# A change to a kernel

A Trainium2 kernel in Tile for eight cores. Each change is traced through the code before it is run; then its result is given, and at the end why.

## The inputs

From the reference program:

~~~python
kernel_name = 'mk_seq_postln_d1_jaxref_r4_25c299'
_drawn_inputs = setup_float32
def setup_float32(seed: int=0):
    np.random.seed(seed)
    _w = jnp.asarray
    def _L0_attn_setup():
        import jax, jax.numpy as jnp
        import numpy as np
        EPS = 1.1920929e-07
        NUM_HEADS = 16
        SOFTCAP = 50.0
        def rms_norm(x):
            return x * jax.lax.rsqrt(jnp.mean(x * x, axis=-1, keepdims=True) + EPS)
        key = jax.random.key(0)
        ks = jax.random.split(key, 5)
        B, S, D = (2, 512, 256)
        x = jax.random.normal(ks[0], (B, S, D), dtype=jnp.float32)
        w_q = jax.random.normal(ks[1], (D, D), dtype=jnp.float32) * 0.02
        w_k = jax.random.normal(ks[2], (D, D), dtype=jnp.float32) * 0.02
        w_v = jax.random.normal(ks[3], (D, D), dtype=jnp.float32) * 0.02
        w_o = jax.random.normal(ks[4], (D, D), dtype=jnp.float32) * 0.02
        return {'x': x, 'w_q': w_q, 'w_k': w_k, 'w_v': w_v, 'w_o': w_o}
    _L0_attn_in = _L0_attn_setup()
    def _L0_ffn_setup():
        import jax, jax.numpy as jnp
        import numpy as np
        EMB = 256
        FF = 4 * EMB
        def _ternary(w):
            scale = jnp.maximum(jnp.mean(jnp.abs(w)), 1e-08)
            w_t = jnp.clip(jnp.round(w / scale), -1.0, 1.0)
            return w + jax.lax.stop_gradient(w_t - w)
        key = jax.random.key(0)
        kx, k1, k2, kb1, kb2 = jax.random.split(key, 5)
        x = jax.random.normal(kx, (4, 512, EMB), dtype=jnp.float32)
        lim1 = 1.0 / np.sqrt(EMB)
        lim2 = 1.0 / np.sqrt(FF)
        W1 = jax.random.uniform(k1, (FF, EMB), jnp.float32, -lim1, lim1)
        b1 = jax.random.uniform(kb1, (FF,), jnp.float32, -lim1, lim1)
        W2 = jax.random.uniform(k2, (EMB, FF), jnp.float32, -lim2, lim2)
        b2 = jax.random.uniform(kb2, (EMB,), jnp.float32, -lim2, lim2)
        return {'x': x, 'W1': W1, 'b1': b1, 'W2': W2, 'b2': b2}
    _L0_ffn_in = _L0_ffn_setup()
    _d = {'L0_attn_x': _L0_attn_in['x'], 'L0_attn_w_q': _L0_attn_in['w_q'], 'L0_attn_w_k': _L0_attn_in['w_k'], 'L0_attn_w_v': _L0_attn_in['w_v'], 'L0_attn_w_o': _L0_attn_in['w_o'], 'L0_ffn_W1': _L0_ffn_in['W1'], 'L0_ffn_b1': _L0_ffn_in['b1'], 'L0_ffn_W2': _L0_ffn_in['W2'], 'L0_ffn_b2': _L0_ffn_in['b2']}
    _x0 = _d['L0_attn_x']
    _d['L0_attn_x'] = jax.random.normal(jax.random.fold_in(jax.random.key(0), 1), (4, 1024, 256), dtype=_x0.dtype)
    del _x0
    return _d
def setup_float32(seed=0):
    import zlib
    import numpy as np
    out = dict(_drawn_inputs(seed))
    spreads = {}
    factors = {'L0_attn_w_q': 5.643,
     'L0_attn_w_k': 5.554,
     'L0_attn_w_v': 4.208,
     'L0_attn_w_o': 4.227,
     'L0_ffn_b1': 23.418,
     'L0_ffn_b2': 64.0}
    for name, (base, spread) in spreads.items():
        noise = np.random.default_rng([zlib.crc32(name.encode()), seed]).standard_normal(out[name].shape)
        drawn = base * np.exp(spread * noise) if base else spread * noise
        out[name] = jnp.asarray(drawn.astype(out[name].dtype))
    for name, factor in factors.items():
        out[name] = (out[name] * factor).astype(out[name].dtype)
    return out
def setup_inputs():
    return {k: jnp.asarray(v).astype(jnp.bfloat16) for k, v in setup_float32(0).items()}
~~~

## The kernel

This version passes the check below.

~~~python
import numpy as np
import ml_dtypes
import concourse.bass as bass
import concourse.tile as tile
from concourse import mybir
from concourse.libnrt import logical_to_physical_core_id, PhysicalAddress
from concourse.replica_groups import get_dma_mask_from_physical
BF = mybir.dt.bfloat16
F32 = mybir.dt.float32
F16 = mybir.dt.float16
ALU = mybir.AluOpType
ACT = mybir.ActivationFunctionType
AX = mybir.AxisListType
S = 1024
D = 256
NQ = 512
EPS_RMS = 1.1920929e-07
EPS_LN = 1e-5
CAP = 50.0
SHIFT = 4.0
FF = 1024
ORDER = (3, 2, 1, 0)
def input_shard_spec():
    return {"L0_attn_x": (("core_a", "core_b"), None, None)}
def _consts():
    p = np.arange(128)
    b16 = (p[:, None] // 16 == p[None, :] // 16) / 16.0
    sel = np.zeros((4, 128, 128))
    for j in range(4):
        for i in range(16):
            for e in range(2):
                sel[e, 32 * j + i, 32 * j + 16 * e + i] = 1
                sel[2 + e, 32 * j + 16 + i, 32 * j + 16 * e + i] = 1
    i = np.arange(32)
    seen = [np.concatenate([2 * i[None, :] + r >= (p % 64)[:, None]] + 2 * [64 + 2 * i[None, :] + r >= p[:, None]], axis=1)
            for r in range(2)]
    par = np.zeros((128, 2))
    par[:, 0] = (p // 16) % 2 == 0
    par[:, 1] = (p // 16) % 2 == 1
    b = np.concatenate([b16, *seen, sel[0], sel[1], sel[2], sel[3]], axis=1)
    return b.astype(ml_dtypes.bfloat16), par.astype(np.float32)
def _plan(t):
    full = []
    for c in range(t):
        for j in range(4):
            bank = []
            for i in range(4):
                e, kb = divmod(4 * c + i, 2 * t)
                bank.append((e, kb, 0, 128, 0, 128 * i, 0, 128))
            full.append((j, bank))
    diag = []
    for j in range(4):
        bank = [(e, 2 * t, 0, 128, 0, 64 * e, 64, 64) for e in range(2)]
        for u in range(2):
            at, q = 128 + 96 * u, 64 * u
            for e in range(2):
                bank.append((e, 2 * t + u, 0, 64, 64 * e, at, q, 32))
                bank.append((e, 2 * t + u, 0, 128, 0, at + 32 + 32 * e, q + 32, 32))
        diag.append((j, bank))
    size = 2 if t < 2 else 3
    groups = [(512, full[i:i + size]) for i in range(0, len(full), size)]
    return groups + [(320, diag[0:2]), (320, diag[2:4])]
def kernel(tc, ins, outs):
    nc = tc.nc
    x = ins["L0_attn_x"]
    out = outs[0]
    pid = nc.partition_id()
    par_r = pid % 2
    cb, cp = _consts()
    cb_d = nc.inline_tensor(cb, name="const_b")
    cp_d = nc.inline_tensor(cp, name="const_p")
    from contextlib import ExitStack
    with ExitStack() as ctx, tc.manual_schedule():
        cst = ctx.enter_context(tc.sbuf_pool(name="cst", bufs=1))
        big = ctx.enter_context(tc.sbuf_pool(name="big", bufs=1))
        wk = ctx.enter_context(tc.sbuf_pool(name="wk", bufs=2))
        ident_t = cst.tile([128, 128], BF, name="ident_t")
        warm = cst.tile([128, 512], BF, name="warm")
        eps_r = cst.tile([128, 1], F32, name="eps_r")
        shift = cst.tile([128, 1], F32, name="shift")
        mhalf = cst.tile([128, 1], F32, name="mhalf")
        junk = cst.tile([128, 1], F32, name="junk")
        nc.gpsimd.memset(eps_r[:], EPS_RMS)
        nc.vector.memset(warm[:], 0.0)
        nc.gpsimd.memset(ident_t[:], 1.0)
        nc.gpsimd.affine_select(out=ident_t[:], in_=ident_t[:], pattern=[[-1, 128]], compare_op=ALU.is_equal,
                                fill=0.0, base=0, channel_multiplier=1)
        ident = ident_t[:]
        c_b = cst.tile([128, 832], BF, name="c_b")
        c_p = cst.tile([128, 2], F32, name="c_p")
        b16 = c_b[:, 0:128]
        xb = big.tile([128, 8, D], BF, name="xb")
        xv = x[0].rearrange("(k p) d -> p k d", p=128)
        wq = big.tile([128, 2, D], BF, name="wq")
        wkk = big.tile([128, 2, D], BF, name="wkk")
        wv = big.tile([128, 2, D], BF, name="wv")
        wo = big.tile([128, 2, D], BF, name="wo")
        w1 = big.tile([128, 8, D], BF, name="w1")
        w2 = big.tile([128, 2, FF], BF, name="w2")
        xq = big.tile([128, 4, D], BF, name="xq")
        nc.sync.dma_start(out=xb[:, 0:4, :], in_=xv[:, 0:4, :])
        nc.scalar.dma_start(out=wkk[:], in_=ins["L0_attn_w_k"].rearrange("(t p) d -> p t d", p=128))
        nc.sync.dma_start(out=xb[:, 4:8, :], in_=xv[:, 4:8, :])
        nc.scalar.dma_start(out=wq[:], in_=ins["L0_attn_w_q"].rearrange("(t p) d -> p t d", p=128))
        nc.sync.dma_start(out=c_b[:], in_=cb_d[:])
        nc.sync.dma_start(out=c_p[:], in_=cp_d[:])
        nc.sync.dma_start(out=wv[:], in_=ins["L0_attn_w_v"].rearrange("(t p) d -> p t d", p=128))
        nc.sync.dma_start(out=xq[:].unsqueeze(2), in_=x[0].rearrange("(t p two) d -> p t two d", p=128, two=2)[:, :, bass.ds(par_r, 1), :])
        nc.sync.dma_start(out=wo[:], in_=ins["L0_attn_w_o"].rearrange("(t p) d -> p t d", p=128))
        nc.sync.dma_start(out=w1[:], in_=ins["L0_ffn_W1"].rearrange("(t p) d -> p t d", p=128))
        nc.sync.dma_start(out=w2[:], in_=ins["L0_ffn_W2"].rearrange("(t p) f -> p t f", p=128))
        nc.scalar.activation(out=junk[:], in_=eps_r[:], func=ACT.Abs_reciprocal_sqrt)
        b1 = cst.tile([128, FF], BF, name="b1")
        b2 = cst.tile([128, D], BF, name="b2")
        ones_f = cst.tile([128, 128], F32, name="ones_f")
        ones_r = cst.tile([128, 256], BF, name="ones_r")
        vaug = big.tile([128, 8, 16, 32], BF, name="vaug")
        vlow = big.tile([128, 8, 16, 32], BF, name="vlow")
        nc.gpsimd.memset(shift[:], -SHIFT)
        nc.gpsimd.memset(mhalf[:], -0.5)
        nc.gpsimd.memset(vaug[:, :, :, 16:32], 1.0)
        nc.gpsimd.memset(b1[:], 0.0)
        nc.gpsimd.memset(b2[:], 0.0)
        nc.gpsimd.memset(ones_f[:], 1.0)
        nc.gpsimd.memset(ones_r[:], 1.0)
        nc.sync.dma_start(out=b1[0:1, :], in_=ins["L0_ffn_b1"].rearrange("(o f) -> o f", o=1))
        nc.sync.dma_start(out=b2[0:1, :], in_=ins["L0_ffn_b2"].rearrange("(o f) -> o f", o=1))
        recv = [big.tile([128, 8, D], BF, name=f"recv{t}") for t in range(4)]
        nc.gpsimd.memset(vlow[:], 0.0)
        nc.gpsimd.memset(recv[0][:], 0.0)
        cc = ctx.enter_context(tc.collective(
            replica_groups=[list(range(8))], shared_outs=[r[:] for r in recv], sems=4))
        xT = big.tile([128, 2, S], BF, name="xT")
        wqT = big.tile([128, 2, D], BF, name="wqT")
        wkT = big.tile([128, 2, D], BF, name="wkT")
        wvT = big.tile([128, 2, D], BF, name="wvT")
        woT = big.tile([128, 2, D], BF, name="woT")
        kT = big.tile([128, 2, S], BF, name="kT")
        qx = [big.tile([128, 2, NQ], BF, name=f"qx{e}") for e in range(2)]
        msk = cst.tile([128, 96], BF, name="msk")
        with tc.psum_pool(name="pro", bufs=1) as pro, tc.sbuf_pool(name="prow", bufs=3) as prow:
            def bank(dt, cols, tag="bank", bufs=6):
                return pro.tile([128, cols], dt, name=tag, tag=tag, bufs=bufs)
            def transpose_w(w, wT, tag="bank", bufs=6):
                ps = bank(BF, 1024, tag, bufs)
                for t in range(2):
                    for kt in range(2):
                        nc.tensor.transpose(ps[:, kt * 256 + t * 128: kt * 256 + t * 128 + 128],
                                            w[:, t, kt * 128:(kt + 1) * 128], ident)
                nc.vector.tensor_copy(out=wT[:], in_=ps[:, 0:512].rearrange("p (k d) -> p k d", k=2))
            def transpose_x(half):
                ps = bank(BF, 1024)
                for kt in range(2):
                    for bk in range(4):
                        nc.tensor.transpose(ps[:, kt * 512 + bk * 128:kt * 512 + (bk + 1) * 128],
                                            xb[:, half * 4 + bk, kt * 128:(kt + 1) * 128], ident)
                nc.vector.tensor_copy(out=xT[:, 0, half * 512:(half + 1) * 512], in_=ps[:, 0:512])
                if half == 0:
                    nc.scalar.copy(out=xT[:, 1, half * 512:(half + 1) * 512], in_=ps[:, 512:1024])
                else:
                    nc.vector.tensor_copy(out=xT[:, 1, half * 512:(half + 1) * 512], in_=ps[:, 512:1024])
            wps = bank(F32, 512)
            for _ in range(7):
                nc.tensor.matmul(wps[:], warm[:, 0:128], warm[:], start=True, stop=True)
            transpose_w(wkk, wkT)
            transpose_x(0)
            xTq = xT[:].rearrange("p k (i two) -> p k i two", two=2)
            def project(u):
                kind, T, half = u["kind"], u["T"], u["half"]
                ps = u["ps"] = bank(F32, 512, u["tag"], u["bufs"])
                for kt in range(2):
                    if kind == "k":
                        rhs = xT[:, kt, half * 512:(half + 1) * 512]
                        w = wkT
                    else:
                        rhs = xTq[:, kt, :, bass.ds(par_r, 1)].rearrange("p i o -> p (i o)")
                        w = wqT
                    nc.tensor.matmul(ps[:], w[:, kt, T * 128:(T + 1) * 128], rhs, start=kt == 0, stop=kt == 1)
                sq = u["sq"] = prow.tile([128, 512], BF, name="sq")
                nc.scalar.activation(out=sq[:], in_=ps[:], func=ACT.Square)
            def norm(u):
                kind, T, half, ps = u["kind"], u["T"], u["half"], u["ps"]
                ms = bank(F32, 512, u["tag"], u["bufs"])
                nc.tensor.matmul(ms[:], b16, u["sq"][:], start=True, stop=True)
                rs = prow.tile([128, 512], F32, name="rs")
                nc.scalar.activation(out=rs[:], in_=ms[:], func=ACT.Abs_reciprocal_sqrt, bias=eps_r[:])
                if kind == "k":
                    nc.vector.tensor_tensor(out=kT[:, T, half * 512:(half + 1) * 512], in0=ps[:], in1=rs[:], op=ALU.mult)
                else:
                    for e in range(2):
                        nc.vector.scalar_tensor_tensor(out=qx[e][:, T, :], in0=ps[:], scalar=c_p[:, e:e + 1],
                                                       in1=rs[:], op0=ALU.mult, op1=ALU.mult)
            units = [dict(kind=k, T=T, half=h, tag="bank", bufs=6) for T in range(2) for k, h in (("k", 0), ("k", 1), ("q", 0))]
            units[-1].update(tag="late", bufs=2)
            project(units[0])
            transpose_x(1)
            transpose_w(wq, wqT)
            nc.vector.tensor_copy(
                out=msk[:].unsqueeze(1),
                in_=c_b[:, 128:320].rearrange("p (two i) -> p two i", two=2)[:, bass.ds(par_r, 1), :])
            for i in range(1, 6):
                project(units[i])
                norm(units[i - 1])
                if i == 4:
                    transpose_w(wv, wvT)
            norm(units[5])
        psum = ctx.enter_context(tc.psum_pool(name="ps", bufs=1, reuse_waits="tile"))
        nc.scalar.activation(out=junk[:], in_=eps_r[:], func=ACT.Tanh)
        w1T = big.tile([128, 2, FF], BF, name="w1T")
        w2T = big.tile([128, 8, D], BF, name="w2T")
        def values(kb2):
            ps = psum.tile([128, 512], F32, name="v", tag="m" if kb2 % 2 == 0 else "acc")
            for u in range(2):
                kb = kb2 * 2 + u
                for kt in range(2):
                    nc.tensor.matmul(ps[:, u * 256:(u + 1) * 256], xT[:, kt, kb * 128:(kb + 1) * 128],
                                     wvT[:, kt, :], start=kt == 0, stop=kt == 1)
            nc.vector.tensor_copy(out=vaug[:, kb2 * 2:kb2 * 2 + 2, :, 0:16],
                                  in_=ps[:].rearrange("p (u h i) -> p u h i", u=2, h=16))
        def wo_weights():
            ps = psum.tile([128, 1024], BF, name="m", tag="m")
            for t in range(2):
                for kt in range(2):
                    nc.tensor.transpose(ps[:, kt * 256 + t * 128: kt * 256 + t * 128 + 128],
                                        wo[:, t, kt * 128:(kt + 1) * 128], ident)
            nc.vector.tensor_copy(out=woT[:], in_=ps[:, 0:512].rearrange("p (k d) -> p k d", k=2))
        def ternary(w, nm):
            flat = w[:].rearrange("p a b -> p (a b)")
            sums = cst.tile([128, 4], F32, name=f"sum{nm}")
            tot = cst.tile([128, 1], F32, name=f"tot{nm}")
            thr = cst.tile([128, 3], F32, name=f"thr{nm}")
            tn = big.tile([128, 2048], BF, name=f"tn{nm}")
            def absolute(pc):
                nc.vector.tensor_reduce(out=sums[:, pc:pc + 1], in_=flat[:, pc * 512:(pc + 1) * 512], axis=AX.X, op=ALU.add,
                                        apply_absolute_value=True)
            def total():
                nc.vector.tensor_reduce(out=tot[:], in_=sums[:], axis=AX.X, op=ALU.add)
            def threshold():
                pt = psum.tile([128, 512], F32, name="m", tag="m")
                nc.tensor.matmul(pt[:, 0:1], ones_f[:], tot[:], start=True, stop=True)
                nc.vector.tensor_scalar(out=thr[:, 0:1], in0=pt[:, 0:1], scalar1=1.0 / (FF * D), scalar2=1e-8, op0=ALU.mult, op1=ALU.max)
                nc.vector.tensor_scalar(out=thr[:, 1:2], in0=thr[:, 0:1], scalar1=0.5, scalar2=None, op0=ALU.mult)
                nc.vector.tensor_scalar(out=thr[:, 2:3], in0=thr[:, 0:1], scalar1=-0.5, scalar2=None, op0=ALU.mult)
            def cut(pc):
                sl = slice(pc * 512, (pc + 1) * 512)
                neg = wk.tile([128, 512], BF, name="neg")
                nc.vector.tensor_scalar(out=neg[:], in0=flat[:, sl], scalar1=thr[:, 2:3], scalar2=None, op0=ALU.is_lt)
                nc.vector.scalar_tensor_tensor(out=tn[:, sl], in0=flat[:, sl], scalar=thr[:, 1:2], in1=neg[:],
                                               op0=ALU.is_gt, op1=ALU.subtract)
            return tn, [lambda: (absolute(0), absolute(1)), lambda: (absolute(2), absolute(3), total()), threshold,
                        lambda: (cut(0), cut(1)), lambda: (cut(2), cut(3))]
        def w1_transpose(t1, kt):
            t1v = t1[:].rearrange("p (t d) -> p t d", t=8)
            ps = psum.tile([128, 1024], BF, name="m", tag="m")
            for ft in range(8):
                nc.tensor.transpose(ps[:, ft * 128:(ft + 1) * 128], t1v[:, ft, kt * 128:(kt + 1) * 128], ident)
            nc.vector.tensor_copy(out=w1T[:, kt, :], in_=ps[:])
        def w2_transpose(t2, f4):
            t2v = t2[:].rearrange("p (t f) -> p t f", t=2)
            ps = psum.tile([128, 1024], BF, name="m", tag="m")
            for u in range(4):
                for ot in range(2):
                    nc.tensor.transpose(ps[:, u * 256 + ot * 128:u * 256 + ot * 128 + 128],
                                        t2v[:, ot, (f4 * 4 + u) * 128:(f4 * 4 + u + 1) * 128], ident)
            nc.vector.tensor_copy(out=w2T[:, f4 * 4:(f4 + 1) * 4, :], in_=ps[:].rearrange("p (u d) -> p u d", u=4))
        selv = c_b[:, 320:832].rearrange("p (s m) -> p s m", s=4)
        class Tile:
            pass
        def make_tile(t):
            c = Tile()
            c.t = t
            c.plan = _plan(t)
            c.acc = [None, None]
            c.evs = [None, None]
            c.total = sum(len(bank) for _, g in c.plan for _, bank in g)
            c.left = [c.total, c.total]
            c.seen = set()
            c.yT = wk.tile([128, 2, 128], BF, name="yT", bufs=4)
            c.zT = wk.tile([128, 2, 128], BF, name="zT", bufs=4)
            c.h = wk.tile([128, 8, 128], F32, name="h", bufs=3) if t else None
            c.hT = wk.tile([128, 8, 128], BF, name="hT", bufs=4)
            return c
        class Pair:
            pass
        def scores(pr):
            pr.sc = []
            for c, T, cols, grp in pr.items:
                sc = psum.tile([128, 3, 512], F32, name="sc", tag="sc", bufs=2)
                for i in range(len(grp[0][1])):
                    for b, (j, bank) in enumerate(grp):
                        e, kb, k0, kn, p0, col, q0, w = bank[i]
                        q0 += 128 * c.t
                        nc.tensor.matmul(sc[p0:p0 + kn, b, col:col + w],
                                         kT[32 * j:32 * j + 32, T, kb * 128 + k0:kb * 128 + k0 + kn],
                                         qx[e][32 * j:32 * j + 32, T, q0:q0 + w], start=True, stop=True)
                pr.sc.append(sc)
        def tanhs(pr):
            pr.th = wk.tile([128, 3072], F16, name="th", bufs=3)
            at = 0
            pr.spans = []
            for (c, T, cols, grp), sc in zip(pr.items, pr.sc):
                n = cols * len(grp)
                nc.scalar.activation(out=pr.th[:, at:at + n].rearrange("p (b w) -> p b w", w=cols),
                                     in_=sc[:, 0:len(grp), 0:cols], func=ACT.Tanh, scale=1.0 / (4.0 * CAP))
                pr.spans.append(at)
                at += n
            pr.size = at
        def exps(pr):
            pr.pt = wk.tile([128, 3072], BF, name="pt", bufs=3)
            nc.scalar.activation(out=pr.pt[:, 0:pr.size], in_=pr.th[:, 0:pr.size], func=ACT.Exp, scale=CAP, bias=shift[:])
        def masks(pr):
            for (c, T, cols, grp), at in zip(pr.items, pr.spans):
                if cols == 320:
                    view = pr.pt[:, at:at + cols * len(grp)].rearrange("p (b w) -> p b w", w=cols)
                    v = view[:, :, 128:320].rearrange("p b (u w) -> p b u w", u=2)
                    nc.vector.tensor_tensor(out=v, in0=v, op=ALU.mult,
                                            in1=msk[:].unsqueeze(1).unsqueeze(1).to_broadcast([128, len(grp), 2, 96]))
        def pv(pr):
            for (c, T, cols, grp), at in zip(pr.items, pr.spans):
                view = pr.pt[:, at:at + cols * len(grp)].rearrange("p (b w) -> p b w", w=cols)
                if c.acc[T] is None:
                    c.acc[T] = psum.tile([128, 2, 256], F32, name="acc", tag="acc")
                acc = c.acc[T]
                for i in range(len(grp[0][1])):
                    for b, (j, bank) in enumerate(grp):
                        e, kb, k0, kn, p0, col, q0, w = bank[i]
                        h = 8 * T + 2 * j + e
                        c.left[T] -= 1
                        first = (T, j) not in c.seen
                        c.seen.add((T, j))
                        val = vlow if kn == 64 else vaug
                        nc.tensor.matmul(acc[32 * j:32 * j + 32, e, q0:q0 + w], val[:, kb, h, :],
                                         view[:, b, col:col + w], start=first, stop=c.left[T] < 4,
                                         skip_group_check=True)
                if c.left[T] == 0:
                    ev = c.evs[T] = wk.tile([128, 2, 128], BF, name="ev", bufs=2)
                    nc.vector.tensor_copy(out=ev[:], in_=acc[:, :, 0:128])
                    tasks.append((normalize, c, T))
                    if T == 1:
                        tasks.append((attn_out, c))
                        tasks.append((normed_rows, c))
                        if c.t:
                            tasks.append((hidden, c, 0))
                            tasks.append((hidden, c, 4))
        def normalize(c, T):
            ev = c.evs[T]
            yl = psum.tile([128, 2, 128], F32, name="m", tag="m")
            for k in (1, 0):
                for e in range(2):
                    nc.tensor.matmul(yl[:, k, :], selv[:, 2 * k + e, :], ev[:, e, :], start=e == 0, stop=e == 1)
            rl = wk.tile([128, 128], F32, name="rl")
            nc.vector.reciprocal(out=rl[:], in_=yl[:, 1, :])
            nc.vector.tensor_tensor(out=c.yT[:, T, :], in0=yl[:, 0, :], in1=rl[:], op=ALU.mult)
        def statistics(src):
            st = wk.tile([128, 6], F32, name="st", bufs=4)
            mv = wk.tile([128, 2], F32, name="mv", bufs=4)
            ve = wk.tile([128, 1], F32, name="ve", bufs=4)
            rstd = wk.tile([128, 1], F32, name="rstd", bufs=4)
            nc.vector.bn_stats(out=st[:], in_=src)
            nc.vector.bn_aggr(out=mv[:], in_=st[:])
            nc.gpsimd.tensor_scalar(out=ve[:], in0=mv[:, 1:2], scalar1=EPS_LN, scalar2=None, op0=ALU.add)
            nc.gpsimd.tensor_tensor(out=rstd[:], in0=ve[:], in1=mhalf[:], op=ALU.pow)
            return mv, rstd
        def attn_out(c):
            wops = psum.tile([128, 512], F32, name="m", tag="m")
            for J in range(2):
                nc.tensor.matmul(wops[:, 0:256], c.yT[:, J, :], woT[:, J, :], start=J == 0, stop=J == 1)
            c.r = wk.tile([128, 256], F32, name="r", bufs=3)
            nc.vector.tensor_tensor(out=c.r[:], in0=wops[:, 0:256], in1=xq[:, c.t, :], op=ALU.add)
            c.st = statistics(c.r[:])
        def normed_rows(c):
            mv, rstd = c.st
            zb = wk.tile([128, 256], BF, name="zb", bufs=3)
            nc.vector.tensor_scalar(out=zb[:], in0=c.r[:], scalar1=mv[:, 0:1], scalar2=rstd[:], op0=ALU.subtract, op1=ALU.mult)
            tp = psum.tile([128, 1024], BF, name="m", tag="m")
            for kt in range(2):
                nc.tensor.transpose(tp[:, kt * 128:(kt + 1) * 128], zb[:, kt * 128:(kt + 1) * 128], ident)
            c.z = wk.tile([128, 256], F32, name="z", bufs=4)
            nc.vector.tensor_scalar(out=c.z[:], in0=c.r[:], scalar1=mv[:, 0:1], scalar2=rstd[:], op0=ALU.subtract, op1=ALU.mult)
            nc.vector.tensor_copy(out=c.zT[:], in_=tp[:, 0:256].rearrange("p (k q) -> p k q", k=2))
        def up(hp, c, f):
            for u in range(4):
                ft = f + u
                nc.tensor.matmul(hp[:, u, :], b1[:, ft * 128:(ft + 1) * 128], ones_r[:, 0:128], start=True, stop=False)
                for kt in range(2):
                    nc.tensor.matmul(hp[:, u, :], w1T[:, kt, ft * 128:(ft + 1) * 128], c.zT[:, kt, :], start=False, stop=kt == 1)
        def hidden(c, f):
            hp = psum.tile([128, 4, 128], F32, name="m", tag="m")
            up(hp, c, f)
            nc.vector.tensor_copy(out=c.h[:, f:f + 4, :], in_=hp[:])
        def down(fp, c, f):
            if f == 0:
                nc.tensor.matmul(fp, ones_r[:, 0:128], b2[:], start=True, stop=False)
            for ft in range(f, f + 4):
                nc.tensor.matmul(fp, c.hT[:, ft, :], w2T[:, ft, :], start=False, stop=ft == 7)
        def residual(fp, c):
            c.r2 = wk.tile([128, 256], F32, name="r2", bufs=3)
            nc.vector.tensor_tensor(out=c.r2[:], in0=fp, in1=c.z[:], op=ALU.add)
            c.st2 = statistics(c.r2[:])
        def result(c):
            mv, rstd = c.st2
            c.ob = big.tile([128, D], BF, name=f"ob{c.t}")
            nc.vector.tensor_scalar(out=c.ob[:], in0=c.r2[:], scalar1=mv[:, 0:1], scalar2=rstd[:], op0=ALU.subtract, op1=ALU.mult)
        def store(tl):
            ov = out[:, 256 * tl:256 * (tl + 1), :].rearrange("b (p two) d -> p b (two d)", two=2)
            nc.sync.dma_start(out=ov, in_=recv[tl][:].rearrange("p (b two) d -> p b (two d)", two=2))
        def ship(c):
            slot = c.t
            inc = cc.remote_dma_broadcast_einops(recv[slot][:], c.ob[:], remote_sem=cc.sems[slot], repeat="R p f -> S p R f")
            cc.wait_inc(cc.sems[slot], inc, acquire=[recv[slot][:]])
            store(slot)
        def ship_root(c):
            slot = c.t
            for arm in tc.SwitchCoreId([mybir.EngineType.Pool], n=256):
                rank = arm.logical % 8
                root = logical_to_physical_core_id(arm.logical - rank, arm.node_id_4, trn_type="TRN2")
                pa = PhysicalAddress.from_phys(root, node_id=arm.node_id_4)
                mask = get_dma_mask_from_physical(int(arm) % 128, root)
                use = [e for e in range(16) if mask >> e & 1][:8]
                cc.remote_dma(recv[slot][:, rank, :], c.ob[:], remote_sem=cc.sems[slot], pid=pa.pnc,
                              routing_id=pa.rid, dma_engine_mask=sum(1 << e for e in use))
                if rank == 0:
                    cc.wait_inc(cc.sems[slot], 64, acquire=[recv[slot][:]])
        t1, tasks1 = ternary(w1, "1")
        t2, tasks2 = ternary(w2, "2")
        tasks = [(wo_weights,)] + [(f,) for f in tasks1] + [(w1_transpose, t1, 0), (w1_transpose, t1, 1)] \
            + [(f,) for f in tasks2] + [(w2_transpose, t2, 0), (w2_transpose, t2, 1)]
        def run(n=1):
            for _ in range(n):
                if tasks:
                    f, *a = tasks.pop(0)
                    f(*a)
        tiles = [make_tile(t) for t in ORDER]
        pairs = []
        for c in tiles:
            mine = [(c, T, cols, grp) for T in range(2) for cols, grp in c.plan]
            for i in range(0, len(mine), 2):
                pr = Pair()
                pr.items = mine[i:i + 2]
                pairs.append(pr)
        scores(pairs[0])
        tanhs(pairs[0])
        values(0)
        values(1)
        scores(pairs[1])
        values(2)
        values(3)
        for e in range(2):
            nc.gpsimd.tensor_copy(out=vlow[64 * e:64 * e + 64].rearrange("p k (h e) i -> p k h e i", e=2)[:, :, :, e, :],
                                  in_=vaug[0:64].rearrange("p k (h e) i -> p k h e i", e=2)[:, :, :, e, :])
        last = len(pairs) - 1
        for i, pr in enumerate(pairs):
            if i < last:
                tanhs(pairs[i + 1])
            exps(pr)
            if i + 2 <= last:
                scores(pairs[i + 2])
            if i < last:
                run()
            masks(pr)
            pv(pr)
            if i < last:
                run()
        c3, c2, c1, c0 = tiles
        while tasks and tasks[0][1] is not c0:
            run()
        for c in (c3, c2, c1):
            nc.scalar.activation(out=c.hT[:], in_=c.h[:], func=ACT.Gelu)
        fps = psum.tile([128, 3, 512], F32, name="sc", tag="sc", bufs=2)
        hps = psum.tile([128, 3, 512], F32, name="sc", tag="sc", bufs=2)
        fp = [hps[:, 2, 0:256]] + [fps[:, k, 0:256] for k in range(3)]
        while tasks and tasks[0][0] is not attn_out:
            run()
        run()
        down(fp[3], c3, 0)
        down(fp[3], c3, 4)
        run()
        assert not tasks
        residual(fp[3], c3)
        down(fp[2], c2, 0)
        for f in (0, 4):
            hp = hps[:, f // 4, :].rearrange("p (u q) -> p u q", u=4)
            up(hp, c0, f)
            nc.scalar.activation(out=c0.hT[:, f:f + 4, :], in_=hp, func=ACT.Gelu)
        result(c3)
        ship(c3)
        down(fp[2], c2, 4)
        residual(fp[2], c2)
        down(fp[1], c1, 0)
        down(fp[0], c0, 0)
        down(fp[0], c0, 4)
        down(fp[1], c1, 4)
        result(c2)
        ship(c2)
        residual(fp[0], c0)
        residual(fp[1], c1)
        result(c0)
        result(c1)
        ship(c1)
        ship_root(c0)
        store(0)
~~~

## The check

Each version is built for the chip and then run in the instruction-level simulator with its race detector on. The run must end, and the outputs must be finite and agree with the reference within bounds. A version can fail by a data race, a semaphore race, a deadlock, NaN or inf, wrong values, a read of memory that it has not written, or a refusal by the build. The simulator fills memory that was never written with NaN and refuses most reads of bytes that still belong to an earlier tile. Tile gives a tile its slot at its first write; tiles of one tag take their slots in the order in which the code first writes them, while other ready work may be reordered; a deadlock over slots is found when the kernel is built.

## Change 1, to the kernel above

~~~diff
--- before.py
+++ after.py
@@ -19,7 +19,7 @@
 CAP = 50.0
 SHIFT = 4.0
 FF = 1024
-ORDER = (3, 2, 1, 0)
+ORDER = (0, 1, 2, 3)
 def input_shard_spec():
     return {"L0_attn_x": (("core_a", "core_b"), None, None)}
 def _consts():
@@ -46,16 +46,17 @@
             bank = []
             for i in range(4):
                 e, kb = divmod(4 * c + i, 2 * t)
-                bank.append((e, kb, 0, 128, 0, 128 * i, 0, 128))
+                bank.append((e, kb, 128 * i, 0, 128, False))
             full.append((j, bank))
     diag = []
     for j in range(4):
-        bank = [(e, 2 * t, 0, 128, 0, 64 * e, 64, 64) for e in range(2)]
+        bank = [(e, 2 * t, 64 * e, 64, 64, False) for e in range(2)]
         for u in range(2):
             at, q = 128 + 96 * u, 64 * u
             for e in range(2):
-                bank.append((e, 2 * t + u, 0, 64, 64 * e, at, q, 32))
-                bank.append((e, 2 * t + u, 0, 128, 0, at + 32 + 32 * e, q + 32, 32))
+                bank.append((e, 2 * t + u, at, q, 32, True))
+            for e in range(2):
+                bank.append((e, 2 * t + u, at + 32 + 32 * e, q + 32, 32, False))
         diag.append((j, bank))
     size = 2 if t < 2 else 3
     groups = [(512, full[i:i + size]) for i in range(0, len(full), size)]
@@ -111,6 +112,8 @@
         nc.sync.dma_start(out=w2[:], in_=ins["L0_ffn_W2"].rearrange("(t p) f -> p t f", p=128))
         nc.scalar.activation(out=junk[:], in_=eps_r[:], func=ACT.Abs_reciprocal_sqrt)
         b1 = cst.tile([128, FF], BF, name="b1")
+        b1c = cst.tile([8, 128], BF, name="b1c")
+        b1T = cst.tile([128, 8], F32, name="b1T")
         b2 = cst.tile([128, D], BF, name="b2")
         ones_f = cst.tile([128, 128], F32, name="ones_f")
         ones_r = cst.tile([128, 256], BF, name="ones_r")
@@ -119,15 +122,15 @@
         nc.gpsimd.memset(shift[:], -SHIFT)
         nc.gpsimd.memset(mhalf[:], -0.5)
         nc.gpsimd.memset(vaug[:, :, :, 16:32], 1.0)
-        nc.gpsimd.memset(b1[:], 0.0)
-        nc.gpsimd.memset(b2[:], 0.0)
-        nc.gpsimd.memset(ones_f[:], 1.0)
-        nc.gpsimd.memset(ones_r[:], 1.0)
+        nc.gpsimd.memset(vlow[:], 0.0)
+        nc.vector.memset(ones_f[:], 1.0)
+        nc.vector.memset(ones_r[:], 1.0)
+        nc.vector.memset(b1[:], 0.0)
         nc.sync.dma_start(out=b1[0:1, :], in_=ins["L0_ffn_b1"].rearrange("(o f) -> o f", o=1))
-        nc.sync.dma_start(out=b2[0:1, :], in_=ins["L0_ffn_b2"].rearrange("(o f) -> o f", o=1))
+        nc.sync.dma_start(out=b1c[:], in_=ins["L0_ffn_b1"].rearrange("(t p) -> t p", p=128))
+        nc.sync.dma_start(out=b2[:], in_=ins["L0_ffn_b2"].rearrange("(o f) -> o f", o=1).to_broadcast([128, D]))
         recv = [big.tile([128, 8, D], BF, name=f"recv{t}") for t in range(4)]
-        nc.gpsimd.memset(vlow[:], 0.0)
-        nc.gpsimd.memset(recv[0][:], 0.0)
+        nc.gpsimd.memset(recv[ORDER[-1]][:], 0.0)
         cc = ctx.enter_context(tc.collective(
             replica_groups=[list(range(8))], shared_outs=[r[:] for r in recv], sems=4))
         xT = big.tile([128, 2, S], BF, name="xT")
@@ -136,7 +139,9 @@
         wvT = big.tile([128, 2, D], BF, name="wvT")
         woT = big.tile([128, 2, D], BF, name="woT")
         kT = big.tile([128, 2, S], BF, name="kT")
+        qf = big.tile([128, 2, NQ], BF, name="qf")
         qx = [big.tile([128, 2, NQ], BF, name=f"qx{e}") for e in range(2)]
+        kz = big.tile([128, 2, 8, 128], BF, name="kz")
         msk = cst.tile([128, 96], BF, name="msk")
         with tc.psum_pool(name="pro", bufs=1) as pro, tc.sbuf_pool(name="prow", bufs=3) as prow:
             def bank(dt, cols, tag="bank", bufs=6):
@@ -166,50 +171,61 @@
             transpose_x(0)
             xTq = xT[:].rearrange("p k (i two) -> p k i two", two=2)
             def project(u):
-                kind, T, half = u["kind"], u["T"], u["half"]
+                kind, T, half, n = u["kind"], u["T"], u["half"], u["n"]
                 ps = u["ps"] = bank(F32, 512, u["tag"], u["bufs"])
                 for kt in range(2):
                     if kind == "k":
                         rhs = xT[:, kt, half * 512:(half + 1) * 512]
                         w = wkT
                     else:
-                        rhs = xTq[:, kt, :, bass.ds(par_r, 1)].rearrange("p i o -> p (i o)")
+                        rhs = xTq[:, kt, half * 256:(half + 1) * 256, bass.ds(par_r, 1)].rearrange("p i o -> p (i o)")
                         w = wqT
-                    nc.tensor.matmul(ps[:], w[:, kt, T * 128:(T + 1) * 128], rhs, start=kt == 0, stop=kt == 1)
+                    nc.tensor.matmul(ps[:, 0:n], w[:, kt, T * 128:(T + 1) * 128], rhs, start=kt == 0, stop=kt == 1)
                 sq = u["sq"] = prow.tile([128, 512], BF, name="sq")
-                nc.scalar.activation(out=sq[:], in_=ps[:], func=ACT.Square)
+                nc.scalar.activation(out=sq[:, 0:n], in_=ps[:, 0:n], func=ACT.Square)
             def norm(u):
-                kind, T, half, ps = u["kind"], u["T"], u["half"], u["ps"]
+                kind, T, half, n, ps = u["kind"], u["T"], u["half"], u["n"], u["ps"]
                 ms = bank(F32, 512, u["tag"], u["bufs"])
-                nc.tensor.matmul(ms[:], b16, u["sq"][:], start=True, stop=True)
+                nc.tensor.matmul(ms[:, 0:n], b16, u["sq"][:, 0:n], start=True, stop=True)
                 rs = prow.tile([128, 512], F32, name="rs")
-                nc.scalar.activation(out=rs[:], in_=ms[:], func=ACT.Abs_reciprocal_sqrt, bias=eps_r[:])
+                nc.scalar.activation(out=rs[:, 0:n], in_=ms[:, 0:n], func=ACT.Abs_reciprocal_sqrt, bias=eps_r[:])
+                dst = kT if kind == "k" else qf
+                dst = dst[:, T, half * n:(half + 1) * n]
+                nc.vector.tensor_tensor(out=dst, in0=ps[:, 0:n], in1=rs[:, 0:n], op=ALU.mult)
                 if kind == "k":
-                    nc.vector.tensor_tensor(out=kT[:, T, half * 512:(half + 1) * 512], in0=ps[:], in1=rs[:], op=ALU.mult)
+                    eng = nc.vector if (T, half) == (0, 0) else nc.gpsimd
+                    low = dst.rearrange("p (k c) -> p k c", c=128)[:, :, 0:64]
+                    for e in range(2):
+                        eng.tensor_scalar(out=kz[:, T, 4 * half:4 * half + 4, 64 * e:64 * e + 64], in0=low,
+                                          scalar1=c_p[:, e:e + 1], scalar2=None, op0=ALU.mult)
                 else:
                     for e in range(2):
-                        nc.vector.scalar_tensor_tensor(out=qx[e][:, T, :], in0=ps[:], scalar=c_p[:, e:e + 1],
-                                                       in1=rs[:], op0=ALU.mult, op1=ALU.mult)
-            units = [dict(kind=k, T=T, half=h, tag="bank", bufs=6) for T in range(2) for k, h in (("k", 0), ("k", 1), ("q", 0))]
-            units[-1].update(tag="late", bufs=2)
+                        nc.vector.tensor_scalar(out=qx[e][:, T, half * n:(half + 1) * n], in0=dst,
+                                                scalar1=c_p[:, e:e + 1], scalar2=None, op0=ALU.mult)
+            units = [dict(kind=k, T=T, half=h, n=n, tag="bank", bufs=6)
+                     for h in range(2) for T in range(2) for k, n in (("k", 512), ("q", 256))]
+            for u in units[-2:]:
+                u.update(tag="late", bufs=2)
             project(units[0])
+            transpose_w(wq, wqT)
             transpose_x(1)
-            transpose_w(wq, wqT)
+            project(units[1])
+            norm(units[0])
             nc.vector.tensor_copy(
                 out=msk[:].unsqueeze(1),
                 in_=c_b[:, 128:320].rearrange("p (two i) -> p two i", two=2)[:, bass.ds(par_r, 1), :])
-            for i in range(1, 6):
+            for i in range(2, len(units)):
                 project(units[i])
                 norm(units[i - 1])
                 if i == 4:
                     transpose_w(wv, wvT)
-            norm(units[5])
+            norm(units[-1])
         psum = ctx.enter_context(tc.psum_pool(name="ps", bufs=1, reuse_waits="tile"))
         nc.scalar.activation(out=junk[:], in_=eps_r[:], func=ACT.Tanh)
         w1T = big.tile([128, 2, FF], BF, name="w1T")
         w2T = big.tile([128, 8, D], BF, name="w2T")
         def values(kb2):
-            ps = psum.tile([128, 512], F32, name="v", tag="m" if kb2 % 2 == 0 else "acc")
+            ps = psum.tile([128, 512], F32, name="v", tag="m")
             for u in range(2):
                 kb = kb2 * 2 + u
                 for kt in range(2):
@@ -217,13 +233,19 @@
                                      wvT[:, kt, :], start=kt == 0, stop=kt == 1)
             nc.vector.tensor_copy(out=vaug[:, kb2 * 2:kb2 * 2 + 2, :, 0:16],
                                   in_=ps[:].rearrange("p (u h i) -> p u h i", u=2, h=16))
+            for e in range(2):
+                nc.gpsimd.tensor_copy(
+                    out=vlow[64 * e:64 * e + 64, 2 * kb2:2 * kb2 + 2].rearrange("p k (h e) i -> p k h e i", e=2)[:, :, :, e, :],
+                    in_=vaug[0:64, 2 * kb2:2 * kb2 + 2].rearrange("p k (h e) i -> p k h e i", e=2)[:, :, :, e, :])
         def wo_weights():
             ps = psum.tile([128, 1024], BF, name="m", tag="m")
             for t in range(2):
                 for kt in range(2):
                     nc.tensor.transpose(ps[:, kt * 256 + t * 128: kt * 256 + t * 128 + 128],
                                         wo[:, t, kt * 128:(kt + 1) * 128], ident)
+            nc.tensor.transpose(ps[:, 512:520], b1c[:], ident[0:8, 0:8])
             nc.vector.tensor_copy(out=woT[:], in_=ps[:, 0:512].rearrange("p (k d) -> p k d", k=2))
+            nc.vector.tensor_copy(out=b1T[:], in_=ps[:, 512:520])
         def ternary(w, nm):
             flat = w[:].rearrange("p a b -> p (a b)")
             sums = cst.tile([128, 4], F32, name=f"sum{nm}")
@@ -277,7 +299,7 @@
             c.seen = set()
             c.yT = wk.tile([128, 2, 128], BF, name="yT", bufs=4)
             c.zT = wk.tile([128, 2, 128], BF, name="zT", bufs=4)
-            c.h = wk.tile([128, 8, 128], F32, name="h", bufs=3) if t else None
+            c.h = wk.tile([128, 8, 128], F32, name="h", bufs=3) if t != ORDER[-1] else None
             c.hT = wk.tile([128, 8, 128], BF, name="hT", bufs=4)
             return c
         class Pair:
@@ -288,11 +310,13 @@
                 sc = psum.tile([128, 3, 512], F32, name="sc", tag="sc", bufs=2)
                 for i in range(len(grp[0][1])):
                     for b, (j, bank) in enumerate(grp):
-                        e, kb, k0, kn, p0, col, q0, w = bank[i]
+                        e, kb, col, q0, w, shared = bank[i]
                         q0 += 128 * c.t
-                        nc.tensor.matmul(sc[p0:p0 + kn, b, col:col + w],
-                                         kT[32 * j:32 * j + 32, T, kb * 128 + k0:kb * 128 + k0 + kn],
-                                         qx[e][32 * j:32 * j + 32, T, q0:q0 + w], start=True, stop=True)
+                        if shared and e:
+                            continue
+                        keys = kz[32 * j:32 * j + 32, T, kb, :] if shared else kT[32 * j:32 * j + 32, T, kb * 128:(kb + 1) * 128]
+                        rhs = qf if shared else qx[e]
+                        nc.tensor.matmul(sc[:, b, col:col + w], keys, rhs[32 * j:32 * j + 32, T, q0:q0 + w], start=True, stop=True)
                 pr.sc.append(sc)
         def tanhs(pr):
             pr.th = wk.tile([128, 3072], F16, name="th", bufs=3)
@@ -323,12 +347,12 @@
                 acc = c.acc[T]
                 for i in range(len(grp[0][1])):
                     for b, (j, bank) in enumerate(grp):
-                        e, kb, k0, kn, p0, col, q0, w = bank[i]
+                        e, kb, col, q0, w, shared = bank[i]
                         h = 8 * T + 2 * j + e
                         c.left[T] -= 1
                         first = (T, j) not in c.seen
                         c.seen.add((T, j))
-                        val = vlow if kn == 64 else vaug
+                        val = vlow if shared else vaug
                         nc.tensor.matmul(acc[32 * j:32 * j + 32, e, q0:q0 + w], val[:, kb, h, :],
                                          view[:, b, col:col + w], start=first, stop=c.left[T] < 4,
                                          skip_group_check=True)
@@ -339,7 +363,7 @@
                     if T == 1:
                         tasks.append((attn_out, c))
                         tasks.append((normed_rows, c))
-                        if c.t:
+                        if c.h is not None:
                             tasks.append((hidden, c, 0))
                             tasks.append((hidden, c, 4))
         def normalize(c, T):
@@ -378,21 +402,24 @@
             c.z = wk.tile([128, 256], F32, name="z", bufs=4)
             nc.vector.tensor_scalar(out=c.z[:], in0=c.r[:], scalar1=mv[:, 0:1], scalar2=rstd[:], op0=ALU.subtract, op1=ALU.mult)
             nc.vector.tensor_copy(out=c.zT[:], in_=tp[:, 0:256].rearrange("p (k q) -> p k q", k=2))
-        def up(hp, c, f):
+            nc.gpsimd.tensor_tensor(out=c.z[:], in0=c.z[:], in1=b2[:], op=ALU.add)
+        def bias(hp, f):
             for u in range(4):
-                ft = f + u
-                nc.tensor.matmul(hp[:, u, :], b1[:, ft * 128:(ft + 1) * 128], ones_r[:, 0:128], start=True, stop=False)
+                nc.tensor.matmul(hp[:, u, :], b1[:, (f + u) * 128:(f + u + 1) * 128], ones_r[:, 0:128], start=u == 0, stop=False,
+                                 skip_group_check=True)
+        def up(hp, c, f, biased=False):
+            for u in range(4):
                 for kt in range(2):
-                    nc.tensor.matmul(hp[:, u, :], w1T[:, kt, ft * 128:(ft + 1) * 128], c.zT[:, kt, :], start=False, stop=kt == 1)
+                    nc.tensor.matmul(hp[:, u, :], w1T[:, kt, (f + u) * 128:(f + u + 1) * 128], c.zT[:, kt, :],
+                                     start=kt == 0 and not biased, stop=kt == 1, skip_group_check=biased)
         def hidden(c, f):
             hp = psum.tile([128, 4, 128], F32, name="m", tag="m")
             up(hp, c, f)
-            nc.vector.tensor_copy(out=c.h[:, f:f + 4, :], in_=hp[:])
+            nc.vector.tensor_tensor(out=c.h[:, f:f + 4, :], in0=hp[:], in1=b1T[:, f:f + 4].unsqueeze(2).to_broadcast([128, 4, 128]),
+                                    op=ALU.add)
         def down(fp, c, f):
-            if f == 0:
-                nc.tensor.matmul(fp, ones_r[:, 0:128], b2[:], start=True, stop=False)
             for ft in range(f, f + 4):
-                nc.tensor.matmul(fp, c.hT[:, ft, :], w2T[:, ft, :], start=False, stop=ft == 7)
+                nc.tensor.matmul(fp, c.hT[:, ft, :], w2T[:, ft, :], start=ft == 0, stop=ft == 7)
         def residual(fp, c):
             c.r2 = wk.tile([128, 256], F32, name="r2", bufs=3)
             nc.vector.tensor_tensor(out=c.r2[:], in0=fp, in1=c.z[:], op=ALU.add)
@@ -423,7 +450,7 @@
                     cc.wait_inc(cc.sems[slot], 64, acquire=[recv[slot][:]])
         t1, tasks1 = ternary(w1, "1")
         t2, tasks2 = ternary(w2, "2")
-        tasks = [(wo_weights,)] + [(f,) for f in tasks1] + [(w1_transpose, t1, 0), (w1_transpose, t1, 1)] \
+        tasks = [(values, 1), (wo_weights,), (values, 2), (values, 3)] + [(f,) for f in tasks1] + [(w1_transpose, t1, 0), (w1_transpose, t1, 1)] \
             + [(f,) for f in tasks2] + [(w2_transpose, t2, 0), (w2_transpose, t2, 1)]
         def run(n=1):
             for _ in range(n):
@@ -440,14 +467,8 @@
                 pairs.append(pr)
         scores(pairs[0])
         tanhs(pairs[0])
+        scores(pairs[1])
         values(0)
-        values(1)
-        scores(pairs[1])
-        values(2)
-        values(3)
-        for e in range(2):
-            nc.gpsimd.tensor_copy(out=vlow[64 * e:64 * e + 64].rearrange("p k (h e) i -> p k h e i", e=2)[:, :, :, e, :],
-                                  in_=vaug[0:64].rearrange("p k (h e) i -> p k h e i", e=2)[:, :, :, e, :])
         last = len(pairs) - 1
         for i, pr in enumerate(pairs):
             if i < last:
@@ -461,41 +482,43 @@
             pv(pr)
             if i < last:
                 run()
-        c3, c2, c1, c0 = tiles
-        while tasks and tasks[0][1] is not c0:
+        ca, cb, cd, cz = tiles
+        while tasks and tasks[0][1] is not cz:
             run()
-        for c in (c3, c2, c1):
+        for c in (ca, cb, cd):
             nc.scalar.activation(out=c.hT[:], in_=c.h[:], func=ACT.Gelu)
         fps = psum.tile([128, 3, 512], F32, name="sc", tag="sc", bufs=2)
         hps = psum.tile([128, 3, 512], F32, name="sc", tag="sc", bufs=2)
         fp = [hps[:, 2, 0:256]] + [fps[:, k, 0:256] for k in range(3)]
+        hp = [hps[:, k, :].rearrange("p (u q) -> p u q", u=4) for k in range(2)]
+        for f in range(2):
+            bias(hp[f], 4 * f)
         while tasks and tasks[0][0] is not attn_out:
             run()
         run()
-        down(fp[3], c3, 0)
-        down(fp[3], c3, 4)
+        down(fp[1], ca, 0)
+        down(fp[1], ca, 4)
         run()
         assert not tasks
-        residual(fp[3], c3)
-        down(fp[2], c2, 0)
-        for f in (0, 4):
-            hp = hps[:, f // 4, :].rearrange("p (u q) -> p u q", u=4)
-            up(hp, c0, f)
-            nc.scalar.activation(out=c0.hT[:, f:f + 4, :], in_=hp, func=ACT.Gelu)
-        result(c3)
-        ship(c3)
-        down(fp[2], c2, 4)
-        residual(fp[2], c2)
-        down(fp[1], c1, 0)
-        down(fp[0], c0, 0)
-        down(fp[0], c0, 4)
-        down(fp[1], c1, 4)
-        result(c2)
-        ship(c2)
-        residual(fp[0], c0)
-        residual(fp[1], c1)
-        result(c0)
-        result(c1)
-        ship(c1)
-        ship_root(c0)
-        store(0)
+        residual(fp[1], ca)
+        for f in range(2):
+            up(hp[f], cz, 4 * f, biased=True)
+            nc.scalar.activation(out=cz.hT[:, 4 * f:4 * f + 4, :], in_=hp[f], func=ACT.Gelu)
+        result(ca)
+        ship(ca)
+        down(fp[2], cb, 0)
+        down(fp[2], cb, 4)
+        residual(fp[2], cb)
+        down(fp[0], cz, 0)
+        down(fp[0], cz, 4)
+        down(fp[3], cd, 0)
+        down(fp[3], cd, 4)
+        result(cb)
+        ship(cb)
+        residual(fp[0], cz)
+        residual(fp[3], cd)
+        result(cz)
+        result(cd)
+        ship(cd)
+        ship_root(cz)
+        store(cz.t)
~~~

### Trace

**Step 1. The hunks in order.**
- `ORDER` becomes (0, 1, 2, 3), so the last tile is t=3.
- `_plan` entries shrink to `(e, kb, col, q0, w, shared)`, and each u now lists two shared entries first.
- New SBUF tiles are `b1c` [8,128], `b1T` [128,8], `qf` [128,2,512] and `kz` [128,2,8,128]. `b2` becomes a broadcast DMA, memsets move between engines, and `recv[ORDER[-1]]` is zeroed.
- `project` and `norm` take a width n. The units become eight, the last two with tag "late", `bufs=2`. `transpose_w(wq, wqT)` and `norm(units[0])` move earlier.
- `values` uses tag "m" only, fills `vlow` for its own blocks, and three of its calls become tasks.
- `wo_weights` also transposes `b1c`.
- `scores` uses `kz`/`qf` for shared entries, and `pv` takes `vlow` for them.
- `normed_rows`, `up`, `bias`, `hidden` and `down` move the bias additions.
- The tail renames the tiles and pre-writes the bias into `hps`.

**Step 2. Plan, scores and `kz`.** Does one matmul replace the two 64-row ones? For T=0, j=0, u=0 in tile 0, the keys are `kz[0:32, 0, 0, :]`. Columns 0:64 are the low keys times `c_p[:, 0]`, and columns 64:128 the same keys times `c_p[:, 1]`. Against the unmasked `qf`, rows 0:64 give head e=0 and rows 64:128 give head e=1, which is the old layout. `if shared and e: continue` skips the duplicate, and both PV entries read the same columns with `vlow`, which holds zeros in the other half. The view `low` is [128,4,64] and matches `kz[:, T, 4*half:4*half+4, 64*e:64*e+64]`. This agrees.

**Step 3. Values before use.** Tile 0 has `full` empty, so pair 0 is T=0 and pair 1 is T=1, over blocks 0 and 1; `values(0)` precedes the loop. At i=0 the first `run()` is `values(1)` and the second `wo_weights`; at i=1 they are `values(2)` and `values(3)`. Tile 1 starts at pair 2 and needs blocks 0 to 3. Everything is written in time, and the `vlow` memset stands earlier on Pool as a tracked access.

**Step 4. The projection units.** The comprehension runs h outermost, then T, then (k, 512), (q, 256):
- 0: k T0 h0
- 1: q T0 h0
- 2: k T1 h0
- 3: q T1 h0
- 4: k T0 h1
- 5: q T0 h1
- 6: k T1 h1
- 7: q T1 h1

`xTq[:, kt, half*256:(half+1)*256, ...]` covers positions 0..511 for half 0 and 512..1023 for half 1. Both `transpose_x` calls come before `project(units[1])`. Widths and destinations match: `dst[:, T, half*n:(half+1)*n]` is 512 wide for k and 256 for q.

**Step 5. PSUM slots of tag "bank".** There are six slots. The first writes are `wps`, wkk, x0, u0.ps, wq, x1, u1.ps, ms0, u2.ps, ms1 and so on. u1.ps takes the slot of `wps`, which was written and never read, and ms0 the slot of wkk after its copy. At most about three projection tiles are live at once, so six slots move on. The last "bank" tile is ms5.

**Step 6. PSUM slots of tag "late".** The lines are `for u in units[-2:]: u.update(tag="late", bufs=2)`, then `ps = u["ps"] = bank(F32, 512, u["tag"], u["bufs"])` in `project` and `ms = bank(F32, 512, u["tag"], u["bufs"])` in `norm`. Two units now make four tiles: ps6, ms6, ps7 and ms7. Can two slots carry them?
- Trip i=6: `project(units[6])` first writes ps6 in late slot 0. `norm(units[5])` uses "bank".
- Trip i=7: `project(units[7])` first writes ps7 in late slot 1. `norm(units[6])` then wants a slot for ms6.
- After the loop, `norm(units[-1])` wants one for ms7.

**Step 7. Who releases ps6 or ps7 before ms6?** The readers of ps6 are the Square in `project` and `nc.vector.tensor_tensor(out=dst, in0=ps[:, 0:n], in1=rs[:, 0:n], op=ALU.mult)` in `norm(units[6])`. That multiply needs `rs`, which is the activation of ms6, and ms6 needs its matmul, which needs a slot. So ps6 cannot be released before ms6 is written.

For ps7, the multiply stands in `norm(units[-1])` and needs ms7, which comes after ms6 in the same tag. Slot 1 is held as well. The cycle is ms6 matmul → slot 0 → multiply on ps6 → `rs` → ms6 matmul.

**Step 8. Could reordering break it?** Tiles of one tag take their first writes in code order, and ps7 is written before ms6. Were ms6 first, ps6 and ms6 would fit in the two slots. In the earlier code only `units[-1]` was late, so one ps and one ms filled exactly two slots, which shows why that count worked. Nothing else uses the tag. The cycle holds on every schedule and for every core.

**Step 9. Build refusals that could precede it.** The psum budget in `pro` is 6 + 2 = 8 banks, which fits the eight that the Trainium skill gives. `nc.tensor.transpose(ps[:, 512:520], b1c[:], ident[0:8, 0:8])` takes [8,128] to [128,8] in bf16, with an even run at an aligned byte offset of 1024. Pool's new operands, `kz`, `kT`, `c_p`, `c.z` and `b2`, are all SBUF, so the rule against Pool touching PSUM is kept. SBUF growth is about 6.3 KiB per partition, for `qf`, `kz`, `b1c` and `b1T`.

**Step 10. The tail.** `bias` starts only u=0 of each bank. That start clears the bits of the whole 2 KiB bank, so u=1..3 overwrite and the later `up(..., biased=True)` adds. `fp[0]` lies in bank 2 of `hps`, apart from `hp`. `b2` reaches the residual through `c.z`, after `zT` was taken from `zb`. `b1T[:, f:f+4]` has partition p and column ft, matching row `ft*128+p`. This closes.

**Step 11. Weighing.** The attention algebra, the value schedule and the bias moves hold up. The "late" tag does not: four tiles with three needed at once in two slots, closed into a cycle by the multiply on ps6. It should be met when the kernel is built, before any value is computed. The forecast is a deadlock over slots.

Verdict before the run: it deadlocks (chance of passing: 4 in 100).

### Result

The version deadlocked.

~~~text
concourse.bass_interp.DeadlockException: Deadlock detected!
Tile late_318 (needed by I-319, InstMatmult from kernel.py::189) is waiting for a slot of tag 'late' (without tag= or offset=, a tile's tag is its name) of pool 'pro' (bufs=2); all of that tag's slots are held by late_301, late_313.
If the tiles on a line above must be live at the same time, raise bufs= for their tag or give some of them another tag.
Core 0, ins I-321, InstActivation from kernel.py::191 deadlocked waiting for instruction I-319, InstMatmult from kernel.py::189 to complete in instruction I-321
Core 0, ins I-322, InstTensorTensor from kernel.py::194 deadlocked waiting for instruction I-321, InstActivation from kernel.py::191 to complete in instruction I-322
Core 0, ins I-323, InstTensorScalarPtr from kernel.py::199 deadlocked waiting for instruction I-322, InstTensorTensor from kernel.py::194 to complete in instruction I-323
Core 0, ins I-324, InstTensorScalarPtr from kernel.py::199 deadlocked waiting for instruction I-322, InstTensorTensor from kernel.py::194 to complete in instruction I-324
Core 0, ins I-324, InstTensorScalarPtr from kernel.py::199 deadlocked waiting for instruction I-323, InstTensorScalarPtr from kernel.py::199 to start in instruction I-324
Core 0, ins I-326, InstMatmult from kernel.py::189 deadlocked waiting for instruction I-319, InstMatmult from kernel.py::189 to start in instruction I-326
Core 0, ins I-328, InstActivation from kernel.py::191 deadlocked waiting for instruction I-326, InstMatmult from kernel.py::189 to complete in instruction I-328
Core 0, ins I-328, InstActivation from kernel.py::191 deadlocked waiting for instruction I-321, InstActivation from kernel.py::191 to start in instruction I-328
Core 0, ins I-329, InstTensorTensor from kernel.py::194 deadlocked waiting 
~~~

## Trying a fix

Steps 6 and 7 found it: late_318 is ms6, held off by late_301 (ps6) and late_313 (ps7) under bufs=2. The same slip sits on `ev`: `ORDER` now fills five `ev` tiles by pair 8, but eighteen queued tasks put the first `normalize` at pair 9, against bufs=2.

~~~diff
--- before.py
+++ after.py
@@ -205,6 +205,5 @@
             units = [dict(kind=k, T=T, half=h, n=n, tag="bank", bufs=6)
                      for h in range(2) for T in range(2) for k, n in (("k", 512), ("q", 256))]
-            for u in units[-2:]:
-                u.update(tag="late", bufs=2)
+            units[-1].update(tag="late", bufs=2)
             project(units[0])
             transpose_w(wq, wqT)
@@ -358,5 +357,5 @@
                                          skip_group_check=True)
                 if c.left[T] == 0:
-                    ev = c.evs[T] = wk.tile([128, 2, 128], BF, name="ev", bufs=2)
+                    ev = c.evs[T] = wk.tile([128, 2, 128], BF, name="ev", bufs=5)
                     nc.vector.tensor_copy(out=ev[:], in_=acc[:, :, 0:128])
                     tasks.append((normalize, c, T))
~~~

Only ps7 and ms7 stay late, two tiles for two slots; ps6 and ms6 join the six "bank" slots, where earlier units have released theirs, so PSUM stays at eight banks. Five `ev` slots cover pairs 0, 1, 3, 5 and 8; the sixth copy, at pair 10, follows two `normalize` calls. They add 1.5 KiB per partition to roughly 185 KiB. The remaining risk is a fault in the new tail or bias path that the deadlock hid. Chance of passing: 83 in 100.

The patched version passed the check.

The pass confirms that the two hunks together build and compute right values; neither was run alone, so `bufs=5` is not proven necessary, and the patched version was not run on a chip. The patch cures the printed cycle at its source. It gives up the late tag for `units[6]`, whose two tiles now use "bank", and costs three more 512-byte `ev` slots. The rest of the change stays.

## Why change 1 failed

The rule, given with the check, is that a slot is taken at first write and a tag's tiles are first written in code order. Before the change only `units[-1]` was late, so one `ps` and one `ms` filled its two slots exactly.

For `ev` the rule is that a copy waits until a slot's last reader has run, so that reader must not depend on work behind the copy. Before the change the third copy came at pair 8. Fifteen queued tasks let the first `normalize` run at the end of pair 7, which frees the slot in time.

The build stops while the instructions are being ordered, so no program exists and nothing reaches a chip.

The trace in hindsight. Steps 6 to 8 decided it: they named the very slots and the cycle that the message prints.

One risk was never counted in the trace. The 18 initial tasks precede the first `normalize`, and only 7 have run when `pv` at i=3 wants a third `ev`, with `bufs=2`. Both earlier `ev` tiles then still await `normalize`. The later `cut` work stands behind that copy on Vector, and `w1_transpose` on the tensor engine waits for it. A second deadlock was likely; no run showed it, since the patched version raised the count to 5 in the same try. By the code five slots carry the order as written: the sixth copy comes at pair 10, after both `normalize` calls of tile 0 at pair 9.

To carry over. When more units are moved onto a small PSUM tag, count every tile each unit draws from it and write out the first-write order until the earliest tile's last reader; a software-pipelined loop that projects one unit ahead of `norm` needs a third slot once two successive units draw from the tag. When tiles are reordered or tasks are queued ahead of a reader, recount in the same way each tag whose reader waits in that queue.
